# A change to a kernel

A Trainium2 kernel in Tile. Each change is traced through the code before it is run; then its result is given, and at the end why.

## The inputs

From the reference program:

~~~python
kernel_name = 'mk_adj_resnorm_d2_adj_512_c99611'
def setup_inputs(seed: int = 0):
    np.random.seed(seed)
    _w = jnp.asarray
    def _rec_inputs():
        import jax
        import jax.numpy as jnp
        _gk = jax.random.key(seed)
        x = -0.0002928 + 1 * jax.random.normal(jax.random.fold_in(_gk, 1), (128, 128, 512), jnp.float32)
        _a = jax.random.bernoulli(jax.random.fold_in(_gk, 2), 0.125, (128, 128, 128))
        adj = _a
        return x, adj
    x, adj = _rec_inputs()
    def _L0_gnn_setup():
        import jax, jax.numpy as jnp
        import numpy as np
        QUERY_DIM = 512
        HEADS = 4
        DIM_HEAD = 64
        INNER = HEADS * DIM_HEAD
        B, N = (4, 2048)
        key = jax.random.key(seed)
        ks = jax.random.split(key, 6)
        s = 1.0 / np.sqrt(QUERY_DIM)
        x = jax.random.normal(ks[0], (B, N, QUERY_DIM), dtype=jnp.float32)
        adjacency_mask = jax.random.randint(ks[1], (B, N, N), 0, 2) > 0
        Wq = jax.random.normal(ks[2], (QUERY_DIM, INNER), dtype=jnp.float32) * s
        Wk = jax.random.normal(ks[3], (QUERY_DIM, INNER), dtype=jnp.float32) * s
        Wv = jax.random.normal(ks[4], (QUERY_DIM, INNER), dtype=jnp.float32) * s
        Wo = jax.random.normal(ks[5], (INNER, QUERY_DIM), dtype=jnp.float32) * (1.0 / np.sqrt(INNER))
        bo = jnp.zeros((QUERY_DIM,), dtype=jnp.float32)
        return {'x': x, 'adjacency_mask': adjacency_mask, 'Wq': Wq, 'Wk': Wk, 'Wv': Wv, 'Wo': Wo, 'bo': bo}
    _L0_gnn_all = _L0_gnn_setup()
    _L0_gnn_in = {k: v for k, v in _L0_gnn_all.items() if k in ('Wq', 'Wk', 'Wv', 'Wo', 'bo', )}
    del _L0_gnn_all
    def _L1_gnn_setup():
        import jax, jax.numpy as jnp
        import numpy as np
        EMB = 512
        HEADS = 8
        HEAD_DIM = 64
        INNER = HEADS * HEAD_DIM
        B, S = (2, 2048)
        SCALE = HEAD_DIM ** (-0.5)
        MIN_SCORE = -1000000000.0
        LN_EPS = 1e-05
        key = jax.random.key(seed)
        ks = jax.random.split(key, 6)
        x = jax.random.normal(ks[0], (B, S, EMB), dtype=jnp.float32)
        graph_mask = jax.random.uniform(ks[1], (B, S, S)) < 0.05
        gamma = jnp.ones((EMB,), jnp.float32)
        beta = jnp.zeros((EMB,), jnp.float32)
        w_qkv = jax.random.normal(ks[2], (3 * INNER, EMB), jnp.float32) * EMB ** (-0.5)
        w_out = jax.random.normal(ks[3], (EMB, INNER), jnp.float32) * INNER ** (-0.5)
        b_out = jnp.zeros((EMB,), jnp.float32)
        return {'x': x, 'graph_mask': graph_mask, 'gamma': gamma, 'beta': beta, 'w_qkv': w_qkv, 'w_out': w_out, 'b_out': b_out}
    _L1_gnn_all = _L1_gnn_setup()
    _L1_gnn_in = {k: v for k, v in _L1_gnn_all.items() if k in ('gamma', 'beta', 'w_qkv', 'w_out', 'b_out', )}
    del _L1_gnn_all
    return {
        "x": x,
        "adj": adj,
        "L0_gnn_Wq": _L0_gnn_in["Wq"],
        "L0_gnn_Wk": _L0_gnn_in["Wk"],
        "L0_gnn_Wv": _L0_gnn_in["Wv"],
        "L0_gnn_Wo": _L0_gnn_in["Wo"],
        "L0_gnn_bo": _L0_gnn_in["bo"],
        "L1_gnn_gamma": _L1_gnn_in["gamma"],
        "L1_gnn_beta": _L1_gnn_in["beta"],
        "L1_gnn_w_qkv": _L1_gnn_in["w_qkv"],
        "L1_gnn_w_out": _L1_gnn_in["w_out"],
        "L1_gnn_b_out": _L1_gnn_in["b_out"],
    }
~~~

## The kernel

This version passes the check below.

~~~python
from contextlib import ExitStack
import numpy as np
import concourse.bass as bass
import concourse.tile as tile
from concourse import mybir
from concourse._compat import with_exitstack
from concourse.masks import make_identity
F32 = mybir.dt.float32
U8 = mybir.dt.uint8
AF = mybir.ActivationFunctionType
ALU = mybir.AluOpType
AX = mybir.AxisListType
PSUM = bass.MemoryType.PSUM
P = 128
D = 64
G = 2
EPS = 1e-5
NEG0 = -float(np.finfo(np.float32).max)
NEG1 = -1e9
SCALE = D ** -0.5
@with_exitstack
def kernel_body(ctx: ExitStack, tc: tile.TileContext, x, adj, wq, wk, wv, wo, bo,
                            gamma, beta, w_qkv, w_out, b_out, out):
    nc = tc.nc
    B, N, E = x.shape
    KC = E // P
    NG = B // G
    T = G * N
    INNER = (wq.shape[1], w_out.shape[1])
    HEADS = (INNER[0] // D, INNER[1] // D)
    const = ctx.enter_context(tc.tile_pool(name="const", bufs=1))
    one = ctx.enter_context(tc.tile_pool(name="one", bufs=1))
    two = ctx.enter_context(tc.tile_pool(name="two", bufs=2))
    three = ctx.enter_context(tc.tile_pool(name="three", bufs=3))
    four = ctx.enter_context(tc.tile_pool(name="four", bufs=4))
    dram = ctx.enter_context(tc.tile_pool(name="dram", bufs=2, space=bass.MemoryType.DRAM))
    ps_mm = ctx.enter_context(tc.tile_pool(name="ps_mm", bufs=6, space=PSUM))
    ps_st = ctx.enter_context(tc.tile_pool(name="ps_st", bufs=1, space=PSUM))
    ctx.enter_context(tc.manual_schedule())
    def mm_tile(name):
        return ps_mm.tile([P, 512], F32, tag="mm", name=name)
    later = []
    def flush(n=0):
        while len(later) > n:
            later.pop(0)()
    X, M = {}, {}
    def load(g):
        if g >= NG:
            return
        X[g] = four.tile([P, G, E], F32, tag="x", name=f"x_{g}")
        M[g] = four.tile([P, G, N], U8, tag="m", bufs=6, name=f"m_{g}")
        nc.sync.dma_start(X[g], x[g * G:(g + 1) * G].rearrange("b n e -> n b e"))
        nc.sync.dma_start(M[g], adj[g * G:(g + 1) * G].rearrange("b i j -> i b j"))
    load(0)
    ident = const.tile([P, P], F32, name="ident")
    make_identity(nc, ident)
    eye = const.tile([P, P], U8, name="eye")
    nc.vector.tensor_copy(eye, ident)
    mhalf = const.tile([P, 2], F32, name="mhalf")
    nc.gpsimd.memset(mhalf, -0.5)
    w0 = const.tile([P, KC, 3 * INNER[0]], F32, name="w0")
    for i, w in enumerate((wq, wk, wv)):
        nc.sync.dma_start(w0[:, :, i * INNER[0]:(i + 1) * INNER[0]],
                          w.rearrange("(c p) f -> p c f", p=P))
    nc.scalar.activation(w0[:, :, :INNER[0]], w0[:, :, :INNER[0]], AF.Copy, scale=SCALE)
    load(1)
    wo0 = const.tile([P, INNER[0] // P, E], F32, name="wo0")
    nc.sync.dma_start(wo0, wo.rearrange("(c p) f -> p c f", p=P))
    bias0 = const.tile([P, E], F32, name="bias0")
    nc.sync.dma_start(bias0, bo[None, :].to_broadcast([P, E]))
    bias1 = const.tile([P, E], F32, name="bias1")
    nc.sync.dma_start(bias1, b_out[None, :].to_broadcast([P, E]))
    w1 = const.tile([P, KC, 3 * INNER[1]], F32, name="w1")
    wo1 = const.tile([P, INNER[1] // P, E], F32, name="wo1")
    gb_raw = const.tile([2 * KC, P], F32, name="gb_raw")
    gb = const.tile([P, 2 * KC], F32, name="gb")
    setup = []
    def load_transposed(dst, src, name, scaled=0):
        rows, cols = src.shape
        raws = []
        for r in range(rows // P):
            if name == "w_qkv" and r < 8:
                raw = three.tile([P, cols], F32, tag="h", bufs=8, name=f"{name}_{r}")
            else:
                if r % 4 == 0:
                    four_rows = two.tile([P, 4, cols], F32, tag="qk1", name=f"{name}_{r}")
                raw = four_rows[:, r % 4]
            nc.sync.dma_start(raw, src[r * P:(r + 1) * P, :])
            raws.append(raw)
        def part(r):
            raw = raws[r]
            pt = mm_tile(f"{name}t_{r}")
            for c in range(cols // P):
                nc.tensor.transpose(pt[:, c * P:(c + 1) * P], raw[:, c * P:(c + 1) * P], ident)
            to = dst[:, :, r * P:(r + 1) * P]
            pt = pt.rearrange("p (c f) -> p c f", f=P)
            if r * P < scaled:
                nc.scalar.activation(to, pt, AF.Copy, scale=SCALE)
            elif r % 2:
                nc.scalar.copy(to, pt)
            else:
                nc.vector.tensor_copy(to, pt)
        setup.extend(lambda r=r: part(r) for r in range(rows // P))
    nc.sync.dma_start(gb_raw[:KC], gamma.rearrange("(c p) -> c p", p=P))
    nc.sync.dma_start(gb_raw[KC:], beta.rearrange("(c p) -> c p", p=P))
    def turn_gamma_beta():
        pt = mm_tile("gb_t")
        nc.tensor.transpose(pt[:, :2 * KC], gb_raw, ident[:2 * KC, :2 * KC])
        nc.vector.tensor_copy(gb, pt[:, :2 * KC])
    I1 = INNER[1]
    KH = KC // 2
    w1qk = w1[:, :, :2 * I1].rearrange("p c (t h f) -> p c t h f", t=2, h=2)
    w1v = w1[:, :, 2 * I1:].rearrange("p c (h f) -> p c h f", h=2)
    wsqk = const.tile([P, 3, KH, 2, I1 // 2], F32, name="wsqk")
    wsv = const.tile([P, 3, KH, I1 // 2], F32, name="wsv")
    def weight_sums():
        for w, ws in ((w1qk, wsqk), (w1v, wsv)):
            for c in range(KH):
                if w is w1qk:
                    b11, b12 = w[:, c, :, 0], w[:, c, :, 1]
                    b21, b22 = w[:, KH + c, :, 0], w[:, KH + c, :, 1]
                else:
                    b11, b12 = w[:, c, 0], w[:, c, 1]
                    b21, b22 = w[:, KH + c, 0], w[:, KH + c, 1]
                t2, t3, t4 = ws[:, 0, c], ws[:, 1, c], ws[:, 2, c]
                nc.vector.tensor_sub(t3, b22, b12)
                nc.vector.tensor_sub(b12, b12, b11)
                nc.vector.tensor_sub(t2, b22, b12)
                nc.vector.tensor_sub(t4, b21, t2)
    load_transposed(w1, w_qkv, "w_qkv", scaled=INNER[1])
    setup.append(turn_gamma_beta)
    load_transposed(wo1, w_out, "w_out")
    setup.append(weight_sums)
    W = (w0, w1)
    WO = (wo0, wo1)
    RATIO, H, XT, QK, V = {}, {}, {}, {}, {}
    def put(t, name):
        scr = dram.tile(list(t.shape), F32, tag=name.split("_")[0], name=name)
        nc.sync.dma_start(scr, t)
        return scr
    def fetch(dst, scr):
        src = scr.rearrange("(a r) q x -> r q a x", r=32)
        for q in range(4):
            nc.sync.dma_start(dst[32 * q:32 * q + 32], src[:, q])
    TURNED, SCR, RAW = {}, {}, {}
    def turn(l, g, b):
        if not 0 <= g < NG:
            return
        if b == 0:
            TURNED[l] = one.tile([P, 4, G * KC * 32], F32, tag=f"turned{l}", name=f"turned{l}_{g}")
        src = (X[g][:, b] if l == 0 else H[g, b]).rearrange("p (c a i) -> p a c i", a=4, i=32)
        if l == 0:
            dst = TURNED[l].rearrange("p a (i b c) -> p a b c i", b=G, c=KC)[:, :, b]
        else:
            dst = TURNED[l].rearrange("p a (b c i) -> p a b c i", b=G, c=KC)[:, :, b]
        nc.vector.transpose(dst, src)
        if b == G - 1:
            SCR[l] = put(TURNED[l], f"scr{l}_{g}")
    def arrive(l, g):
        if not 0 <= g < NG:
            return
        if l == 0:
            xT = XT[0, g] = two.tile([P, N, G, KC], F32, tag="xT0", name=f"xT0_{g}")
            fetch(xT.rearrange("p (a j) b c -> p a (j b c)", a=4), SCR[0])
        else:
            RAW[g] = one.tile([P, 4, G, KC, 32], F32, tag="raw", name=f"raw_{g}")
            fetch(RAW[g].rearrange("p a b c i -> p a (b c i)"), SCR[1])
    def first_transposed():
        xT = XT[0, 0] = two.tile([P, N, G, KC], F32, tag="xT0", name="xT0_0")
        for b in range(G):
            pt = mm_tile(f"xt_{b}")
            for c in range(KC):
                nc.tensor.transpose(pt[:, c * N:(c + 1) * N], X[0][:, b, c * P:(c + 1) * P], ident)
            (nc.scalar.copy, nc.vector.tensor_copy)[b](xT[:, :, b].rearrange("p n c -> p c n"),
                                                       pt.rearrange("p (c n) -> p c n", c=KC))
    def finish(g):
        if not 0 <= g < NG:
            return
        raw = RAW[g]
        xT = XT[1, g] = one.tile([P, KC, T], F32, tag="xT1", name=f"xT1_{g}")
        for c in range(KC):
            nc.scalar.activation(xT[:, c, :].rearrange("p (b a j) -> p b a j", b=G, a=4),
                                 raw[:, :, :, c, :].rearrange("p a b j -> p b a j"),
                                 AF.Identity, bias=gb[:, KC + c:KC + c + 1], scale=gb[:, c:c + 1])
        xs = one.tile([P, 4, KH, N], F32, tag="xs", name=f"xs_{g}")
        a = xT.rearrange("p (h c) (b n) -> p b h c n", h=2, b=2)
        s1, s2, s3, s4 = (xs[:, i] for i in range(4))
        for o, a0, a1, op in ((s1, a[:, 1, 0], a[:, 1, 1], ALU.add),
                              (s2, s1, a[:, 0, 0], ALU.subtract),
                              (s3, a[:, 0, 0], a[:, 1, 0], ALU.subtract),
                              (s4, a[:, 0, 1], s2, ALU.subtract)):
            nc.gpsimd.tensor_tensor(o, a0, a1, op=op)
        XS[g] = xs
    XS, ACC, EV = {}, {}, {}
    INTO = {1: ("a", True), 2: ("c", True), 6: ("a", False), 5: ("f", True), 7: ("a", False),
            4: ("a", False), 3: ("f", False)}
    def product(kind, g, i):
        if not 0 <= g < NG:
            return
        xT = XT[1, g].rearrange("p (h c) (b n) -> p b h c n", h=2, b=2)
        xs = XS[g]
        left = {1: xT[:, 0, 0], 2: xT[:, 0, 1], 3: xs[:, 3], 4: xT[:, 1, 1], 5: xs[:, 0],
                6: xs[:, 1], 7: xs[:, 2]}[i]
        w, ws = (w1qk, wsqk) if kind == "qk" else (w1v, wsv)
        def right(c):
            return {1: lambda: w[:, c, :, 0] if kind == "qk" else w[:, c, 0],
                    2: lambda: w[:, KH + c, :, 0] if kind == "qk" else w[:, KH + c, 0],
                    3: lambda: w[:, KH + c, :, 1] if kind == "qk" else w[:, KH + c, 1],
                    4: lambda: ws[:, 2, c], 5: lambda: w[:, c, :, 1] if kind == "qk" else w[:, c, 1],
                    6: lambda: ws[:, 0, c], 7: lambda: ws[:, 1, c]}[i]()
        which, first = INTO[i]
        if first and which == "c":
            ACC[kind, which] = mm_tile(f"{kind}{which}_{g}")
        elif first:
            ACC[kind, which] = ps_st.tile([P, 512], F32, tag=which, name=f"{kind}{which}_{g}")
        acc = ACC[kind, which]
        if kind == "qk":
            todo = [(acc[:, (t * 2 + j) * P:(t * 2 + j + 1) * P], right(c)[:, t, j * P:(j + 1) * P],
                     left[:, c], c) for t in range(2) for j in range(2) for c in range(KH)]
        else:
            todo = [(acc[:, :I1 // 2], left[:, c], right(c), c) for c in range(KH)]
        for n, (o, lhsT, rhs, c) in enumerate(todo):
            nc.tensor.matmul(o, lhsT, rhs, start=first and n == 0, stop=n == len(todo) - 1,
                             skip_group_check=True)
        taken(kind, g, i, acc)
    def taken(kind, g, i, acc):
        if i == 1:
            if kind == "qk":
                QK[1, g] = two.tile([P, 2 * I1 // P, T], F32, tag="qk1", name=f"qk1_{g}")
            else:
                V[1, g] = two.tile([P, G, I1], F32, tag="v1", name=f"v1_{g}")
        n = 512 if kind == "qk" else I1 // 2
        src = acc[:, :n]
        def whole(b, h):
            if kind == "qk":
                return QK[1, g].rearrange("p (t h j) n -> p t h j n", t=2, h=2)[:, :, h, :, b * N:(b + 1) * N]
            return V[1, g][:, b, h * n:(h + 1) * n]
        def like(ap, b, h):
            return ap.rearrange("p (t j n) -> p t j n", t=2, j=2) if kind == "qk" else ap
        if i in (1, 6, 7):
            e = one.tile([P, 512], F32, tag=f"e{i}", name=f"e{kind}{i}_{g}")[:, :n]
            EV[kind, i] = e
            nc.scalar.copy(e, src)
        elif i == 4:
            nc.scalar.copy(whole(1, 0), like(src, 1, 0))
        if i in (2, 3):
            b, h, e = (0, 0, EV[kind, 1]) if i == 2 else (0, 1, EV[kind, 6])
            nc.vector.tensor_add(whole(b, h), like(src, b, h), like(e, b, h))
        elif i == 7:
            f = ACC[kind, "f"][:, :n]
            nc.vector.tensor_add(whole(1, 1), like(f, 1, 1), like(EV[kind, 7], 1, 1))
    def chunk(l, g, n):
        if not 0 <= g < NG:
            return
        xT = XT[l, g]
        I = INNER[l]
        nq = I // P
        if n == 0:
            QK[l, g] = two.tile([P, 2 * nq, T], F32, tag=f"qk{l}", name=f"qk{l}_{g}")
            V[l, g] = two.tile([P, G, I], F32, tag=f"v{l}", name=f"v{l}_{g}")
        pm = mm_tile(f"p{l}_{g}_{n}")
        if n < nq:
            for f in (2 * n, 2 * n + 1):
                for c in range(KC):
                    o = pm[:, (f % 2) * T:(f % 2 + 1) * T]
                    nc.tensor.matmul(o.rearrange("p (b n) -> p b n", b=G),
                                     W[l][:, c, f * P:(f + 1) * P],
                                     xT[:, :, :, c].rearrange("p n b -> p b n"),
                                     start=(c == 0), stop=(c == KC - 1))
            dst = QK[l, g][:, 2 * n:2 * n + 2, :]
            src = pm.rearrange("p (f t) -> p f t", t=T)
        else:
            b = n - nq
            for c in range(KC):
                nc.tensor.matmul(pm[:, :I], xT[:, :, b, c], W[l][:, c, 2 * I:3 * I],
                                 start=(c == 0), stop=(c == KC - 1))
            dst, src = V[l, g][:, b, :], pm[:, :I]
        if (n + l) % 2:
            nc.scalar.copy(dst, src)
        else:
            nc.vector.tensor_copy(dst, src)
    SM, SUM, PT, AT, XB = {}, {}, {}, {}, {}
    def members(k):
        s, b = divmod(k, G)
        return [(l, g, b) for l, g in ((0, s - 1), (1, s - 3)) if 0 <= g < NG]
    def scores(k):
        both = members(k)
        made = []
        for l, g, b in both:
            H_ = HEADS[l]
            qk = QK[l, g]
            ps = [mm_tile(f"sc{l}_{g}_{b}_{s}").rearrange("p (k n) -> p k n", n=N) for s in range(2)]
            t = slice(b * N, (b + 1) * N)
            for h in range(H_):
                r = slice((h % 2) * D, (h % 2 + 1) * D)
                nc.tensor.matmul(ps[h % 2][:, h // 2, :], qk[r, h // 2, t],
                                 qk[r, H_ // 2 + h // 2, t], start=True, stop=True)
            made.append(ps)
        for (l, g, b), ps in zip(both, made):
            K = HEADS[l] // 2
            mask = M[g][:, b, :]
            if l == 1:
                m1 = two.tile([P, N], U8, tag="m1", name=f"m1_{g}_{b}")
                nc.vector.tensor_tensor(m1, mask, eye, op=ALU.max)
                mask = m1
            sm = two.tile([P, 2, K, N], F32, tag=f"sm{l}", bufs=1, name=f"sm{l}_{g}_{b}")
            nc.gpsimd.memset(sm, (NEG0, NEG1)[l])
            for s in range(2):
                nc.vector.copy_predicated(sm[:, s], mask[:, None, :].to_broadcast([P, K, N]),
                                          ps[s][:, :K, :])
            nmax = three.tile([P, 2, K], F32, tag=f"nmax{l}", name=f"nmax{l}_{g}_{b}")
            nc.vector.tensor_reduce(nmax, sm, AX.X, ALU.max, negate=True)
            total = three.tile([P, 2, K], F32, tag=f"total{l}", name=f"total{l}_{g}_{b}")
            SM[l, g, b], SUM[l, g, b] = sm, total
            later.append(lambda sm=sm, nmax=nmax, total=total, K=K: exps(sm, nmax, total, K))
        flush(1)
    def exps(sm, nmax, total, K):
        for s in range(2):
            for k in range(K):
                nc.scalar.activation(sm[:, s, k, :], sm[:, s, k, :], AF.Exp, bias=nmax[:, s, k:k + 1],
                                     accum_out=total[:, s, k:k + 1])
    def normalised(k):
        for l, g, b in members(k):
            K = HEADS[l] // 2
            sm = SM[l, g, b]
            rec = three.tile([P, 2, K], F32, tag=f"rec{l}", name=f"rec{l}_{g}_{b}")
            nc.vector.reciprocal(rec, SUM.pop((l, g, b)))
            nc.gpsimd.tensor_tensor(sm, sm, rec[:, :, :, None].to_broadcast([P, 2, K, N]),
                                    op=ALU.mult)
    def blocks(k):
        both = members(k)
        if not both:
            return
        slots = {0: (0, HEADS[0]), 1: (HEADS[0], HEADS[0] + HEADS[1])}
        t = one.tile([P, 4, sum(HEADS), 32], F32, tag="turned", name=f"turned_{k}")
        pT = one.tile([P, 4, sum(HEADS), 32], F32, tag="pT", name=f"pT_{k}")
        for l, g, b in both:
            lo, hi = slots[l]
            sm = SM.pop((l, g, b)).rearrange("p s k (q r) -> p q (s k) r", r=32)
            nc.vector.transpose(t[:, :, lo:hi, :], sm)
            PT[l, g, b] = pT[:, :, lo:hi, :]
        lo, hi = slots[both[0][0]][0], slots[both[-1][0]][1]
        t, pT = (u[:, :, lo:hi, :].rearrange("p a h i -> p a (h i)") for u in (t, pT))
        SCR["p"] = pT, put(t, f"scrp{hi - lo}_{k}")
    def probs_arrive(k):
        if members(k):
            fetch(*SCR["p"])
    def attend(k):
        both = members(k)
        if not both:
            return
        for l, g, b in both:
            K = HEADS[l] // 2
            pT, v = PT.pop((l, g, b)), V[l, g]
            pm = mm_tile(f"av{l}_{g}_{b}")
            for h in range(HEADS[l]):
                s, kk = h % 2, h // 2
                o = pm[s * D:(s + 1) * D, kk * N:(kk + 1) * N]
                nc.tensor.matmul(o.rearrange("p (a r) -> p a r", r=32),
                                 v[:, b, h * D:(h + 1) * D], pT[:, :, s * K + kk, :],
                                 start=True, stop=True)
            AT[l, g, b] = two.tile([P, INNER[l]], F32, tag=f"aT{l}", name=f"aT{l}_{g}_{b}")
            nc.scalar.copy(AT[l, g, b], pm[:, :INNER[l]])
    def addend(l, k):
        for _, g, b in [m for m in members(k) if m[0] == l]:
            if l == 0:
                xin = X[g][:, b, :]
            else:
                xin = H.pop((g, b))
                nc.scalar.activation(xin, xin, AF.Copy, scale=RATIO.pop((g, b)))
            nc.gpsimd.tensor_tensor(xin, xin, (bias0, bias1)[l], op=ALU.add)
            XB[l, g, b] = xin
    def residual(l, k):
        for _, g, b in [m for m in members(k) if m[0] == l]:
            aT = AT.pop((l, g, b))
            nk = INNER[l] // P
            pm = mm_tile(f"o{l}_{g}_{b}")
            for c in range(nk):
                nc.tensor.matmul(pm, aT[:, c * P:(c + 1) * P], WO[l][:, c, :],
                                 start=(c == 0), stop=(c == nk - 1))
            if l == 0:
                y = three.tile([P, E], F32, tag="h", bufs=8, name=f"h_{g}_{b}")
            else:
                y = two.tile([P, E], F32, tag="y", name=f"y_{g}_{b}")
            nc.vector.tensor_add(y, pm, XB.pop((l, g, b)))
            st = three.tile([P, nc.vector.BN_STATS_DIM], F32, tag="st", name="st")
            nc.vector.bn_stats(st, y)
            mv = three.tile([P, nc.vector.BN_AGGR_DIM], F32, tag="mv", name=f"mv{l}_{g}_{b}")
            nc.vector.bn_aggr(mv, st)
            n = 2 - l
            ve = three.tile([P, 2], F32, tag="ve", name="ve")
            nc.gpsimd.tensor_scalar_add(ve[:, 0:1], mv[:, 1:2], EPS)
            if l == 0:
                nc.gpsimd.tensor_scalar(ve[:, 1:2], mv[:, 1:2], 1.0 + EPS, EPS * EPS,
                                        op0=ALU.mult, op1=ALU.add)
            r = three.tile([P, 2], F32, tag="rstd", name="rstd")
            nc.gpsimd.tensor_tensor(r[:, :n], ve[:, :n], mhalf[:, :n], op=ALU.pow)
            if l == 0:
                ratio = three.tile([P, 1], F32, tag="ratio", bufs=10, name=f"ratio_{g}_{b}")
                nc.gpsimd.tensor_scalar(ratio, ve[:, 1:2], r[:, 0:1], r[:, 1:2], op0=ALU.mult,
                                        op1=ALU.mult)
                RATIO[g, b] = ratio
            later.append(lambda: norms(l, g, b, y, mv, r))
    def norms(l, g, b, y, mv, r):
        n = 1 - l
        nc.vector.tensor_scalar(y, y, mv[:, 0:1], r[:, n:n + 1], op0=ALU.subtract, op1=ALU.mult)
        if l == 0:
            H[g, b] = y
        else:
            nc.sync.dma_start(out[g * G + b], y)
    def step(s):
        def c(n):
            chunk(0, s, n)
        def p(kind, *which, g=s - 2):
            for i in which:
                product(kind, g, i)
            if setup:
                setup.pop(0)()
        k = 2 * s
        scores(k)
        addend(0, k - 1)
        c(0)
        flush()
        p("", g=-1)
        attend(k - 1)
        normalised(k)
        addend(1, k - 1)
        turn(0, s + 1, 0)
        turn(0, s + 1, 1)
        c(1)
        p("", g=-1)
        arrive(0, s + 1)
        residual(0, k - 1)
        blocks(k)
        p("v", 1, 2, g=s - 3)
        flush()
        turn(1, s - 2, 1)
        probs_arrive(k)
        arrive(1, s - 2)
        p("v", 6, 5, g=s - 3)
        residual(1, k - 1)
        p("v", 7, g=s - 3)
        flush()
        p("v", 4, 3, g=s - 3)
        load(s + 2)
        k += 1
        scores(k)
        addend(0, k - 1)
        finish(s - 2)
        c(2)
        flush()
        attend(k - 1)
        normalised(k)
        addend(1, k - 1)
        p("qk", 1)
        residual(0, k - 1)
        blocks(k)
        p("qk", 2)
        flush()
        turn(1, s - 1, 0)
        probs_arrive(k)
        p("qk", 6, 5, 7)
        residual(1, k - 1)
        p("qk", 4)
        flush()
        p("qk", 3)
        c(3)
    first_transposed()
    for s in range(NG + 3):
        step(s)
    assert not setup
    k = 2 * (NG + 3) - 1
    attend(k)
    addend(1, k)
    residual(1, k)
    flush()
_INS = ['x', 'adj', 'L0_gnn_Wq', 'L0_gnn_Wk', 'L0_gnn_Wv', 'L0_gnn_Wo', 'L0_gnn_bo', 'L1_gnn_gamma',
        'L1_gnn_beta', 'L1_gnn_w_qkv', 'L1_gnn_w_out', 'L1_gnn_b_out']
_OUTS = [((128, 128, 512), 'float32')]
def kernel(**inputs):
    import numpy as _np
    import concourse.bacc as _bacc
    import concourse.tile as _tile
    from concourse import mybir as _mybir
    from concourse.bass_utils import run_bass_kernel_spmd as _run
    nc = _bacc.Bacc("TRN2", target_bir_lowering=False, num_devices=1)
    arrays, args = {}, []
    for name in _INS:
        a = _np.ascontiguousarray(inputs[name])
        arrays[f"in_{name}_dram"] = a
        args.append(nc.dram_tensor(f"in_{name}_dram", a.shape, _mybir.dt.from_np(a.dtype), kind="ExternalInput").ap())
    for i, (shape, dtype) in enumerate(_OUTS):
        dt = _mybir.dt.from_np(_np.dtype(dtype))
        args.append(nc.dram_tensor(f"out_{i}_dram", shape, dt, kind="ExternalOutput").ap())
    with _tile.TileContext(nc) as tc:
        kernel_body(tc, *args)
    r = _run(nc, [arrays], core_ids=[0])
    got = tuple(r.results[0][f"out_{i}_dram"] for i in range(len(_OUTS)))
    return got[0]
~~~

## The check

Each version is built for the chip and then run in the instruction-level simulator with its race detector on. The run must end, and the outputs must be finite and agree with the reference within bounds. A version can fail by a data race, a semaphore race, a deadlock, NaN or inf, wrong values, a read of memory that it has not written, or a refusal by the build. The simulator fills memory that was never written with NaN and refuses most reads of bytes that still belong to an earlier tile. Tile gives a tile its slot at its first write; tiles of one tag take their slots in the order in which the code first writes them, while other ready work may be reordered; a deadlock over slots is found when the kernel is built.

## Change 1, to the kernel above

~~~diff
--- before.py
+++ after.py
@@ -39,10 +39,13 @@
     ctx.enter_context(tc.manual_schedule())
     def mm_tile(name):
         return ps_mm.tile([P, 512], F32, tag="mm", name=name)
-    later = []
-    def flush(n=0):
-        while len(later) > n:
+    later, waiting = [], []
+    def flush():
+        while later:
             later.pop(0)()
+    def exponentials(left=0):
+        while len(waiting) > left:
+            waiting.pop(0)()
     X, M = {}, {}
     def load(g):
         if g >= NG:
@@ -148,35 +151,35 @@
             return
         if b == 0:
             TURNED[l] = one.tile([P, 4, G * KC * 32], F32, tag=f"turned{l}", name=f"turned{l}_{g}")
-        src = (X[g][:, b] if l == 0 else H[g, b]).rearrange("p (c a i) -> p a c i", a=4, i=32)
-        if l == 0:
-            dst = TURNED[l].rearrange("p a (i b c) -> p a b c i", b=G, c=KC)[:, :, b]
-        else:
-            dst = TURNED[l].rearrange("p a (b c i) -> p a b c i", b=G, c=KC)[:, :, b]
-        nc.vector.transpose(dst, src)
+        src = X[g][:, b] if l == 0 else H[g, b]
+        nc.vector.transpose(TURNED[l].rearrange("p a (b c i) -> p a b c i", b=G, c=KC)[:, :, b],
+                            src.rearrange("p (c a i) -> p a c i", a=4, i=32))
         if b == G - 1:
             SCR[l] = put(TURNED[l], f"scr{l}_{g}")
     def arrive(l, g):
         if not 0 <= g < NG:
             return
-        if l == 0:
-            xT = XT[0, g] = two.tile([P, N, G, KC], F32, tag="xT0", name=f"xT0_{g}")
-            fetch(xT.rearrange("p (a j) b c -> p a (j b c)", a=4), SCR[0])
-        else:
-            RAW[g] = one.tile([P, 4, G, KC, 32], F32, tag="raw", name=f"raw_{g}")
-            fetch(RAW[g].rearrange("p a b c i -> p a (b c i)"), SCR[1])
+        RAW[l] = one.tile([P, 4, G, KC, 32], F32, tag=f"raw{l}", name=f"raw{l}_{g}")
+        fetch(RAW[l].rearrange("p a b c i -> p a (b c i)"), SCR[l])
     def first_transposed():
-        xT = XT[0, 0] = two.tile([P, N, G, KC], F32, tag="xT0", name="xT0_0")
+        xT = XT[0, 0] = one.tile([P, KC, T], F32, tag="xT0", name="xT0_0")
         for b in range(G):
             pt = mm_tile(f"xt_{b}")
             for c in range(KC):
                 nc.tensor.transpose(pt[:, c * N:(c + 1) * N], X[0][:, b, c * P:(c + 1) * P], ident)
-            (nc.scalar.copy, nc.vector.tensor_copy)[b](xT[:, :, b].rearrange("p n c -> p c n"),
+            (nc.scalar.copy, nc.vector.tensor_copy)[b](xT[:, :, b * N:(b + 1) * N],
                                                        pt.rearrange("p (c n) -> p c n", c=KC))
+    def in_order(g):
+        if not 0 <= g < NG:
+            return
+        xT = XT[0, g] = one.tile([P, KC, T], F32, tag="xT0", name=f"xT0_{g}")
+        for b in range(G):
+            nc.scalar.copy(xT[:, :, b * N:(b + 1) * N].rearrange("p c (a j) -> p a c j", a=4),
+                           RAW[0][:, :, b])
     def finish(g):
         if not 0 <= g < NG:
             return
-        raw = RAW[g]
+        raw = RAW[1]
         xT = XT[1, g] = one.tile([P, KC, T], F32, tag="xT1", name=f"xT1_{g}")
         for c in range(KC):
             nc.scalar.activation(xT[:, c, :].rearrange("p (b a j) -> p b a j", b=G, a=4),
@@ -187,8 +190,8 @@
         s1, s2, s3, s4 = (xs[:, i] for i in range(4))
         for o, a0, a1, op in ((s1, a[:, 1, 0], a[:, 1, 1], ALU.add),
                               (s2, s1, a[:, 0, 0], ALU.subtract),
-                              (s3, a[:, 0, 0], a[:, 1, 0], ALU.subtract),
-                              (s4, a[:, 0, 1], s2, ALU.subtract)):
+                              (s4, a[:, 0, 1], s2, ALU.subtract),
+                              (s3, a[:, 0, 0], a[:, 1, 0], ALU.subtract)):
             nc.gpsimd.tensor_tensor(o, a0, a1, op=op)
         XS[g] = xs
     XS, ACC, EV = {}, {}, {}
@@ -237,18 +240,15 @@
             return V[1, g][:, b, h * n:(h + 1) * n]
         def like(ap, b, h):
             return ap.rearrange("p (t j n) -> p t j n", t=2, j=2) if kind == "qk" else ap
-        if i in (1, 6, 7):
+        if i in (1, 5, 6):
             e = one.tile([P, 512], F32, tag=f"e{i}", name=f"e{kind}{i}_{g}")[:, :n]
             EV[kind, i] = e
             nc.scalar.copy(e, src)
         elif i == 4:
             nc.scalar.copy(whole(1, 0), like(src, 1, 0))
-        if i in (2, 3):
-            b, h, e = (0, 0, EV[kind, 1]) if i == 2 else (0, 1, EV[kind, 6])
-            nc.vector.tensor_add(whole(b, h), like(src, b, h), like(e, b, h))
-        elif i == 7:
-            f = ACC[kind, "f"][:, :n]
-            nc.vector.tensor_add(whole(1, 1), like(f, 1, 1), like(EV[kind, 7], 1, 1))
+        elif i in (2, 3, 7):
+            b, h, e = {2: (0, 0, 1), 3: (0, 1, 6), 7: (1, 1, 5)}[i]
+            nc.vector.tensor_add(whole(b, h), like(src, b, h), like(EV[kind, e], b, h))
     def chunk(l, g, n):
         if not 0 <= g < NG:
             return
@@ -263,16 +263,14 @@
             for f in (2 * n, 2 * n + 1):
                 for c in range(KC):
                     o = pm[:, (f % 2) * T:(f % 2 + 1) * T]
-                    nc.tensor.matmul(o.rearrange("p (b n) -> p b n", b=G),
-                                     W[l][:, c, f * P:(f + 1) * P],
-                                     xT[:, :, :, c].rearrange("p n b -> p b n"),
+                    nc.tensor.matmul(o, W[l][:, c, f * P:(f + 1) * P], xT[:, c, :],
                                      start=(c == 0), stop=(c == KC - 1))
             dst = QK[l, g][:, 2 * n:2 * n + 2, :]
             src = pm.rearrange("p (f t) -> p f t", t=T)
         else:
             b = n - nq
             for c in range(KC):
-                nc.tensor.matmul(pm[:, :I], xT[:, :, b, c], W[l][:, c, 2 * I:3 * I],
+                nc.tensor.matmul(pm[:, :I], xT[:, c, b * N:(b + 1) * N], W[l][:, c, 2 * I:3 * I],
                                  start=(c == 0), stop=(c == KC - 1))
             dst, src = V[l, g][:, b, :], pm[:, :I]
         if (n + l) % 2:
@@ -312,8 +310,8 @@
             nc.vector.tensor_reduce(nmax, sm, AX.X, ALU.max, negate=True)
             total = three.tile([P, 2, K], F32, tag=f"total{l}", name=f"total{l}_{g}_{b}")
             SM[l, g, b], SUM[l, g, b] = sm, total
-            later.append(lambda sm=sm, nmax=nmax, total=total, K=K: exps(sm, nmax, total, K))
-        flush(1)
+            waiting.append(lambda sm=sm, nmax=nmax, total=total, K=K: exps(sm, nmax, total, K))
+        exponentials(1)
     def exps(sm, nmax, total, K):
         for s in range(2):
             for k in range(K):
@@ -419,57 +417,59 @@
         k = 2 * s
         scores(k)
         addend(0, k - 1)
-        c(0)
-        flush()
-        p("", g=-1)
+        residual(1, k - 2)
+        p("qk", 4, g=s - 3)
+        exponentials()
         attend(k - 1)
         normalised(k)
         addend(1, k - 1)
+        flush()
         turn(0, s + 1, 0)
         turn(0, s + 1, 1)
+        c(0)
+        p("", g=-1)
+        blocks(k)
+        arrive(0, s + 1)
+        residual(0, k - 1)
         c(1)
         p("", g=-1)
-        arrive(0, s + 1)
-        residual(0, k - 1)
-        blocks(k)
-        p("v", 1, 2, g=s - 3)
+        probs_arrive(k)
+        p("v", 1, 5, g=s - 3)
         flush()
         turn(1, s - 2, 1)
-        probs_arrive(k)
+        p("v", 2, 6, g=s - 3)
         arrive(1, s - 2)
-        p("v", 6, 5, g=s - 3)
-        residual(1, k - 1)
-        p("v", 7, g=s - 3)
-        flush()
-        p("v", 4, 3, g=s - 3)
+        p("v", 3, 7, g=s - 3)
         load(s + 2)
         k += 1
         scores(k)
         addend(0, k - 1)
-        finish(s - 2)
+        residual(1, k - 2)
         c(2)
-        flush()
+        exponentials()
+        p("v", 4, g=s - 3)
         attend(k - 1)
         normalised(k)
         addend(1, k - 1)
+        flush()
+        finish(s - 2)
+        c(3)
+        blocks(k)
+        residual(0, k - 1)
+        in_order(s + 1)
         p("qk", 1)
-        residual(0, k - 1)
-        blocks(k)
-        p("qk", 2)
+        probs_arrive(k)
         flush()
         turn(1, s - 1, 0)
-        probs_arrive(k)
-        p("qk", 6, 5, 7)
-        residual(1, k - 1)
-        p("qk", 4)
-        flush()
-        p("qk", 3)
-        c(3)
+        p("qk", 5)
+        p("qk", 2, 6)
+        p("qk", 3, 7)
     first_transposed()
     for s in range(NG + 3):
         step(s)
     assert not setup
     k = 2 * (NG + 3) - 1
+    residual(1, k - 1)
     attend(k)
     addend(1, k)
     residual(1, k)
~~~

### Trace

1. The diff, in order.
- `later` splits into `later` (norms) and `waiting` (exps).
- `turn`: layer 0 now uses the `(b c i)` layout.
- `arrive`: both layers fetch into `RAW[l]`, tags `raw0`/`raw1`, bufs 1.
- `first_transposed`: `xT0` becomes `[P, KC, T]` in `one`.
- `in_order` is new: ScalarE copies `RAW[0]` to `xT0`.
- `finish` reads `RAW[1]`; s3 and s4 swap.
- `taken`: evacuations are 1, 5, 6; adds are 2, 3, 7.
- `chunk`: plain slices of `xT`.
- `scores` uses `waiting`.
- `step`: order changed; residual(1) is one half-step later, and product qk 4 moves to the next step.
- Tail: one extra `residual(1, k - 1)`.

2. Layer-0 layout. `TURNED[0][32a+r, q, (b c i)]` comes from 32x32 blocks: partition 32a+r holds feature c*128+32q+r, and i is token 32a+i. `fetch` puts `scr[(a r), q, x]` at partition 32q+r, index a. So `RAW[0][p, a, b, c, j]` is feature c*128+p of token 32a+j in batch b. `in_order` writes `xT[:, :, b*N:(b+1)*N].rearrange("p c (a j) -> p a c j")` from `RAW[0][:, :, b]`, which is also p, a, c, j with shape [128,4,4,32]. The shapes match and each innermost run is 32. `chunk` reads `xT[:, c, :]` as 256 columns b*128+n, the order QK expects, and `xT[:, c, b * N:(b + 1) * N]` for V. `first_transposed` writes `[P, KC, N]` from `p (c n)`, the same layout. Values agree.

3. Does the single `xT0` slot lose data? Step 0: chunk(0,0,0..3) reads xT0_0, then `in_order(1)` follows `c(3)`. Middle step s=10: c(0) to c(3) read xT0_10, then `in_order(11)` writes. At s=63, in_order(64) returns. `RAW[0]` is filled by `arrive(0, s + 1)` in the first half, and its last reader was in_order in step s-1. No wait points forward in program order.

4. The algebra. a holds P1, then P1+P6, then P1+P6+P7, then also P4. f holds P5, then P5+P3. The new order is 1, 5, 2, 6, 3, 7, 4.
- 1: e1=P1, and a starts.
- 5: e5=P5, and f starts.
- 2: whole(0,0)=P2+e1.
- 6: e6=P1+P6.
- 3: whole(0,1)=P5+P3+e6.
- 7: whole(1,1)=P1+P6+P7+e5.
- 4: whole(1,0)=a with P4.

The old code formed (0,1) from f after P3 plus e6, (1,1) from f=P5 plus the a of e7, and (1,0) from a: the same sums. `EV[kind, 5]` is written before 7 reads it, and f's copy is taken before P3 accumulates. The e tags have one slot each, but qk 3,7 finish before the next v 1, and v 7 before qk 1.

5. PSUM groups. Tag a: qk 1,6,7 in step s-1, qk 4 at the start of step s, v 1,6,7 in its first half, v 4 in its second half, then qk 1. A new `a` tile never opens before the old one's 4. Tag f: 5 and 3 are adjacent for each kind. `start=first and n == 0` clears the bank bits once; the Trainium skill's PSUM page says later non-first matmuls overwrite where the bit is clear and add where it is set, so each group is right. Banks: 6+1+1=8, unchanged.

6. Is deferred qk 4 too late? `scores(k)` with k=2s handles layer 1, g=s-3, b=0, and comes before `p("qk", 4, g=s - 3)`. It reads `t = slice(b * N, ...)`, columns 0..127, written by products 2 and 3. Product 4 writes `whole(1, 0)`, columns 128..255, read only by scores(2s+1) later in the step. First trip s=3, g=0: ACC["qk","a"] is that of step 2. Last trip s=66, g=63: present. This closes on the column ranges.

7. V. attend(k-1) in the second half has b=0, g=s-3, and reads `v[:, b]` with b=0, from products 2 and 3 in the first half. b=1 is read in the next step's first half, after v 4. `v1` has two slots: V[1,s-4] is still read in step s, before V[1,s-3] is written. Enough.

8. XT[1] and xs have one slot each. In step s the readers of group s-3 are qk 4 (start of s), v 1, 5, 2, 6, 3, 7 (first half), and v 4 (second half, after `exponentials()`). `finish(s - 2)` now follows v 4 and precedes qk 1. `RAW[1]` of g=s-2 arrives in the first half, and the earlier `finish` was in step s-1. In finish, s4 needs s2 and s3 needs neither, so the swap is free; all operands share partitions.

9. Residual(1) delay. H[g,b] with k0=2(g+1)+b is written in half k0+1. Its layer-1 member is k0+4, addend runs at k0+5, residual now at k0+6. At half h, before residual(0) writes the next one, residual(1) has retired k0=h-6, so live entries stay at or below 6 of 8 slots. AT[1]: residual(1,k-2) reads before attend(k-1) writes, within two slots. XB is keyed by l,g,b. RATIO is still read at k0+5. k=0 gives members(-2), which is empty.

10. Norms. `later` gets norms(1) before the flush that precedes turn(0), and norms(0) after residual(0), flushed before turn(1). First half: residual(0,2s-1) yields H[s-2,1], flush, `turn(1, s - 2, 1)`. Second half: H[s-1,0], flush, `turn(1, s - 1, 0)`. Closure variables belong to each residual call, and a call has at most one member of its l. The tail leaves two y tiles pending, with bufs=2 for `y` and 3 for `mv` and `rstd`. It covers k-1=132 and k=133; the last half covered 131. Complete.

11. Exps. With two members, `exponentials(1)` runs the first and `exponentials()` the second, both before normalised. With one member it waits until `exponentials()`. sm, nmax and total slots are read within the half. blocks then follows normalised; `pT` is refilled by probs_arrive(k) after attend(k-1).

12. Setup pops. Items: 12+1+4+1=18. p calls per step: 11 (six through v 3,7, then v 4 and four qk calls). The 18th pop is the seventh call of step 1; finish(0) and qk 1 come in step 2. QK[1,0] needs a `qk1` slot from the raw rows, last read by pop 17. `assert not setup` holds.

13. Loads. X[s-2]'s last reader is residual(0,2s-1), before `load(s + 2)`, giving four live. M[s-3]..M[s+2] is six of six. SP fetches wait only on work earlier in the code. Two mm tiles per score member, four at most, fit six.

14. Space. xT0 goes from 2x4 KiB to 4 KiB plus raw0 at 4 KiB; raw becomes raw1; e7 becomes e5. No growth.

15. Weighing. No fault was found. The riskiest access is layer-1 `scores(k)` ahead of the deferred product 4, closed by `t = slice(b * N, (b + 1) * N)` against `whole(1, 0)`. Next is the single xT0 slot, closed by `in_order(s + 1)` following `c(3)`. The forecast is a pass.

Verdict before the run: it passes the check (chance of passing: 92 in 100).

### Result

The version passed the check. It also gave the right result on a Trainium2 chip.

## Why change 1 passed

A near version read memory that it had not written, or went out of bounds:

~~~text
RuntimeError: Attempt to read data for sbuf tensor total0_0_0_284 (id: 43) accessed memory that's uninitialized
~~~

From that version to this one:

~~~diff
--- before.py
+++ after.py
@@ -40,8 +40,11 @@
     def mm_tile(name):
         return ps_mm.tile([P, 512], F32, tag="mm", name=name)
-    later = []
-    def flush(n=0):
-        while len(later) > n:
+    later, waiting = [], []
+    def flush():
+        while later:
             later.pop(0)()
+    def exponentials(left=0):
+        while len(waiting) > left:
+            waiting.pop(0)()
     X, M = {}, {}
     def load(g):
@@ -308,6 +311,6 @@
             total = three.tile([P, 2, K], F32, tag=f"total{l}", name=f"total{l}_{g}_{b}")
             SM[l, g, b], SUM[l, g, b] = sm, total
-            later.append(lambda sm=sm, nmax=nmax, total=total, K=K: exps(sm, nmax, total, K))
-        flush(1)
+            waiting.append(lambda sm=sm, nmax=nmax, total=total, K=K: exps(sm, nmax, total, K))
+        exponentials(1)
     def exps(sm, nmax, total, K):
         for s in range(2):
@@ -417,5 +420,5 @@
         residual(1, k - 2)
         p("qk", 4, g=s - 3)
-        flush(1)
+        exponentials()
         attend(k - 1)
         normalised(k)
@@ -444,5 +447,5 @@
         residual(1, k - 2)
         c(2)
-        flush(1)
+        exponentials()
         p("v", 4, g=s - 3)
         attend(k - 1)
~~~

The easiest place to break is between `scores(k)` and `normalised(k)`. The first queues the `exps` closures, whose `accum_out=total` is the only write of `total`, and leaves the last of them unissued; the second reads it through `nc.vector.reciprocal(rec, SUM.pop((l, g, b)))`. The rule comes from the code: every queued `exps` of a half must be issued before its `normalised`.

The change delays layer 1's residual and holds norms past `normalised`, so `exps` get their own list `waiting`. `exponentials(1)` leaves one, and the bare `exponentials()` drains it before `normalised(k)`.

The near version kept one list and called `flush(1)` there. That leaves exactly one closure, which suits a half where `residual(1, k - 2)` has just appended a norm behind the `exps`. At `s = 1`, `k = 2`, `members(2)` is only layer 0, group 0, batch 0, and `members(0)` is empty, so no norm follows. The list holds one `exps`; both `flush(1)` calls leave it, and the reciprocal reads an unwritten tile: `total0_0_0_284`, "memory that's uninitialized". The name matches that first trip. The original kernel was protected by a full `flush()` before `normalised(k)`.

The other moved parts hold too: `in_order(s + 1)` follows `c(3)`, and `scores(k)` for batch 0 reads columns 0 to 127, while the deferred product 4 writes `whole(1, 0)`, columns 128 to 255.

The trace in hindsight. The forecast was right. Step 11 decided it: it traced one member and two members and closed the first on the full `exponentials()` before `normalised`, the very line whose absence the near version's message exposes. Step 6 closed the deferred product by column range and step 10 counted the tail as 132 and 133; both recount correctly, as do the 18 setup items against 11 `p` calls per step. The pass settles the open doubts over the single `xT0` slot, the six `m` slots and the slot order for this build; the separate chip run reported a right result as well.

To carry over. When a deferred-work queue is split or drained only down to a remainder, count its contents at the first trip, where a pipeline stage is still empty, and confirm that the producer of each value is issued before the line that reads it.
